# A change to a kernel

A Trainium2 kernel in Tile. Each change is traced through the code before it is run; then its result is given, and at the end why.

## The inputs

From the reference program:

~~~python
kernel_name = 'mk_gnn_preln_d1_gnn_r8_bad59f'
def setup_inputs(seed: int=0):
    np.random.seed(seed)
    _w = jnp.asarray
    def _rec_inputs():
        import jax
        import jax.numpy as jnp
        _gk = jax.random.key(seed)
        x = -0.0003713 + 1 * jax.random.normal(jax.random.fold_in(_gk, 1), (12500, 256), jnp.float32)
        src = jax.random.randint(jax.random.fold_in(_gk, 2), (200000,), 0, 12500, jnp.int32)
        dst = jnp.minimum((12500 * jax.random.uniform(jax.random.fold_in(_gk, 3), (200000,)) ** 2.0).astype(jnp.int32), 99999)
        _o = jnp.argsort(dst, stable=True)
        src = src[_o]
        dst = dst[_o]
        return (x, src, dst)
    x, src, dst = _rec_inputs()
    def _L0_gnn_setup():
        import jax, jax.numpy as jnp
        import numpy as np
        N, HID, HEADS = (6250, 256, 8)
        D = HID // HEADS
        E = 100000
        def _gnn_layer(x, edge_index, Wq, bq, Wk, bk, Wv, bv, Wskip, bskip, gamma, beta):
            n = x.shape[0]
            src, dst = (edge_index[0], edge_index[1])
            q = (x @ Wq + bq).reshape(n, HEADS, D)
            k = (x @ Wk + bk).reshape(n, HEADS, D)
            v = (x @ Wv + bv).reshape(n, HEADS, D)
            logits = jnp.einsum('ehd,ehd->eh', q[dst], k[src]) / jnp.sqrt(jnp.float32(D))
            seg_max = jax.ops.segment_max(logits, dst, num_segments=n)
            expv = jnp.exp(logits - seg_max[dst])
            denom = jax.ops.segment_sum(expv, dst, num_segments=n)
            attn = expv / denom[dst]
            agg = jax.ops.segment_sum(attn[:, :, None] * v[src], dst, num_segments=n)
            out = agg.reshape(n, HID) + (x @ Wskip + bskip)
            h = jax.nn.gelu(out, approximate=False)
            y = x + h
            mu = jnp.mean(y, axis=-1, keepdims=True)
            var = jnp.var(y, axis=-1, keepdims=True)
            return (y - mu) / jnp.sqrt(var + 1e-05) * gamma + beta
        key = jax.random.key(seed)
        ks = jax.random.split(key, 12)
        s = 0.02
        x = jax.random.normal(ks[0], (N, HID), dtype=jnp.float32)
        edge_index = jax.random.randint(ks[1], (2, E), 0, N, dtype=jnp.int64)
        Wq = jax.random.normal(ks[2], (HID, HID), dtype=jnp.float32) * s
        bq = jnp.zeros((HID,), dtype=jnp.float32)
        Wk = jax.random.normal(ks[3], (HID, HID), dtype=jnp.float32) * s
        bk = jnp.zeros((HID,), dtype=jnp.float32)
        Wv = jax.random.normal(ks[4], (HID, HID), dtype=jnp.float32) * s
        bv = jnp.zeros((HID,), dtype=jnp.float32)
        Wskip = jax.random.normal(ks[5], (HID, HID), dtype=jnp.float32) * s
        bskip = jnp.zeros((HID,), dtype=jnp.float32)
        gamma = jnp.ones((HID,), dtype=jnp.float32)
        beta = jnp.zeros((HID,), dtype=jnp.float32)
        return {'x': x, 'edge_index': edge_index, 'Wq': Wq, 'bq': bq, 'Wk': Wk, 'bk': bk, 'Wv': Wv, 'bv': bv, 'Wskip': Wskip, 'bskip': bskip, 'gamma': gamma, 'beta': beta}
    _L0_gnn_all = _L0_gnn_setup()
    _L0_gnn_in = {k: v for k, v in _L0_gnn_all.items() if k in ('Wq', 'bq', 'Wk', 'bk', 'Wv', 'bv', 'Wskip', 'bskip', 'gamma', 'beta')}
    del _L0_gnn_all
    return {'x': x, 'src': src, 'dst': dst, 'L0_gnn_Wq': _L0_gnn_in['Wq'], 'L0_gnn_bq': _L0_gnn_in['bq'], 'L0_gnn_Wk': _L0_gnn_in['Wk'], 'L0_gnn_bk': _L0_gnn_in['bk'], 'L0_gnn_Wv': _L0_gnn_in['Wv'], 'L0_gnn_bv': _L0_gnn_in['bv'], 'L0_gnn_Wskip': _L0_gnn_in['Wskip'], 'L0_gnn_bskip': _L0_gnn_in['bskip'], 'L0_gnn_gamma': _L0_gnn_in['gamma'], 'L0_gnn_beta': _L0_gnn_in['beta']}
~~~

## The kernel

This version passes the check below. Parts that the changes do not touch are left out, as marked.

~~~python
import math
from contextlib import ExitStack
import concourse.bass as bass
import concourse.tile as tile
from concourse import mybir
from concourse._compat import with_exitstack
from concourse.bass import ds
from concourse.masks import make_identity
F32 = mybir.dt.float32
BF16 = mybir.dt.bfloat16
I32 = mybir.dt.int32
AF = mybir.ActivationFunctionType
OP = mybir.AluOpType
AX = mybir.AxisListType
SP = mybir.EngineType.SP
PSUM = bass.MemoryType.PSUM
DRAM = bass.MemoryType.DRAM
P = 128
HEADS = 8
BIG = 1.0e38
OFF = 1 << 20
EPS = 1e-5
S = 8
K = 3
CH = K * P
WN = 64
PAD = 127.0
IN_RANGE = "every node's number in the tables made on the chip is clamped to the list of nodes"
@with_exitstack
def gnn_kernel(ctx: ExitStack, tc: tile.TileContext, x, src, dst, Wq, bq, Wk, bk, Wv, bv,
               Wskip, bskip, gamma, beta, out):
    nc = tc.nc
    N, HID = x.shape
    E = src.shape[0]
    D = HID // HEADS
    KC = HID // P
    SUMS = HEADS * (D + 1)
    KV = 2 * HID
    NBLK = N // P + 1
    NP = NBLK * P
    NB = next(n for n in (7, 6, 5, 4, 3, 2, 1) if NBLK % n == 0)
    assert HID % P == 0 and NP + P <= OFF and NBLK <= P and N > P
    dram = ctx.enter_context(tc.tile_pool(name="dram", bufs=1, space=DRAM))
    consts = ctx.enter_context(tc.tile_pool(name="consts", bufs=1))
    q_tab = dram.tile([NP + WN, HID], F32, name="q_tab")
    kv_tab = dram.tile([NP, KV], F32, name="kv_tab")
    st_tab = dram.tile([NP, 2], F32, name="st_tab")
    ident = consts.tile([P, P], F32, name="ident")
    make_identity(nc, ident)
# ... lines 50 to 55 left out
    def weights(t, w):
        nc.sync.dma_start(t, w.rearrange("(c p) n -> p c n", p=P))
    def rows(t, a):
        nc.scalar.dma_start(t, bass.AP(tensor=a.tensor, offset=a.offset, ap=[[0, P], [1, HID]]))
    def transposed(pool, psum, h):
        ps = psum.tile([P, KC, P], F32, name="ps_t")
        for c in range(KC):
            nc.tensor.transpose(ps[:, c, :], h[:, c * P:(c + 1) * P], ident)
        hT = pool.tile([P, KC, P], F32, name="hT")
        nc.scalar.copy(hT, ps)
        return hT
    def norm_stats(pool, t, mean, rstd):
        n = t.shape[1]
# ... lines 69 to 74 left out
        nc.scalar.activation(rstd, mv[:, :, 1], AF.Sqrt, bias=eps)
        nc.vector.reciprocal(rstd, rstd)
    def project():
        with tc.tile_pool(name="proj_c", bufs=1) as cpool, \
                tc.tile_pool(name="proj", bufs=2) as pool, \
                tc.tile_pool(name="proj_ps", bufs=2, space=PSUM) as psum:
            w_kv = cpool.tile([P, KC, 2 * HID], F32, name="w_kv")
            w_q = cpool.tile([P, KC, HID], F32, name="w_q")
            for t, w in ((w_kv[:, :, :HID], Wk), (w_kv[:, :, HID:], Wv), (w_q, Wq), (w_s, Wskip)):
                weights(t, w)
            b_kv = cpool.tile([P, 2 * HID], F32, name="b_kv")
            b_q = cpool.tile([P, HID], F32, name="b_q")
            for t, a in ((b_kv[:, :HID], bk), (b_kv[:, HID:], bv), (b_q, bq), (b_s, bskip),
                         (gam, gamma), (bet, beta)):
                rows(t, a)
            qscale = 1.0 / math.sqrt(D)
            nc.vector.tensor_scalar(b_q, b_q, qscale, None, op0=OP.mult)
            zero = cpool.tile([WN, HID], F32, name="zero")
            nc.vector.memset(zero, 0.0)
            nc.scalar.dma_start(q_tab[NP:, :], zero)
            for b0 in range(0, NBLK, NB):
                xt = pool.tile([P, NB, HID], F32, name="x_in")
                blocks = min(NB, N // P - b0)
                if blocks < NB:
                    nc.vector.memset(xt[:, blocks, :], 0.0)
                if blocks:
                    nc.sync.dma_start(xt[:, :blocks, :], x[b0 * P:(b0 + blocks) * P, :]
                                      .rearrange("(b p) d -> p b d", p=P))
                if blocks < NB and N % P:
                    nc.sync.dma_start(xt[:N % P, blocks, :], x[(b0 + blocks) * P:, :])
                mr = pool.tile([P, NB, 2], F32, name="mr")
                norm_stats(pool, xt, mr[:, :, 0], mr[:, :, 1])
                rq = pool.tile([P, NB], F32, name="rq")
                nc.vector.tensor_scalar(rq, mr[:, :, 1], qscale, None, op0=OP.mult)
                hc = pool.tile([P, NB, HID], F32, name="hc")
                for b in range(NB):
                    nc.vector.tensor_scalar(hc[:, b, :], xt[:, b, :], mr[:, b, 0:1], 0.0,
                                            op0=OP.subtract, op1=OP.max)
                qo = pool.tile([P, NB, HID], F32, name="qo")
                kvo = pool.tile([P, NB, KV], F32, name="kvo")
                for b in range(NB):
                    hT = transposed(pool, psum, hc[:, b, :])
                    ps_q = psum.tile([P, HID], F32, name="ps_q")
                    ps_kv = psum.tile([P, 2 * HID], F32, name="ps_kv")
                    for c in range(KC):
                        nc.tensor.matmul(ps_kv, hT[:, c, :], w_kv[:, c, :], start=c == 0,
                                         stop=c == KC - 1)
                    for c in range(KC):
                        nc.tensor.matmul(ps_q, hT[:, c, :], w_q[:, c, :], start=c == 0,
                                         stop=c == KC - 1)
                    rs = mr[:, b, 1:2]
                    nc.vector.scalar_tensor_tensor(kvo[:, b, :], ps_kv, rs, b_kv, op0=OP.mult,
                                                   op1=OP.add)
                    nc.vector.scalar_tensor_tensor(qo[:, b, :], ps_q, rq[:, b:b + 1], b_q,
                                                   op0=OP.mult, op1=OP.add)
# ... lines 130 to 141 stand in the diff
        nmr = pool.tile([P, n], F32, name="nmr")
        nc.vector.scalar_tensor_tensor(nmr, mr[:, :, 0], -1.0, mr[:, :, 1], op0=OP.mult,
                                       op1=OP.mult)
        for b in range(n):
            nc.scalar.activation(h[:, b, :], xt[:, b, :], AF.Relu, scale=mr[:, b, 1:2],
                                 bias=nmr[:, b:b + 1])
        for b in range(n):
            hT = transposed(pool, psum, h[:, b, :])
            ps = psum.tile([P, HID], F32, name="ps_s")
            for c in range(KC):
                nc.tensor.matmul(ps, hT[:, c, :], w_s[:, c, :], start=c == 0, stop=c == KC - 1)
            nc.vector.tensor_tensor(o[:, b, :], ps, o[:, b, :], op=OP.add)
        nc.scalar.activation(o, o, AF.Gelu)
        nc.vector.tensor_add(o, o, h)
        mean = pool.tile([P, n], F32, name="mean2")
        rstd = pool.tile([P, n], F32, name="rstd2")
        norm_stats(pool, o, mean, rstd)
        nm = pool.tile([P, n], F32, name="nm2")
        nc.vector.scalar_tensor_tensor(nm, mean, -1.0, rstd, op0=OP.mult, op1=OP.mult)
        for b in range(n):
            nc.scalar.activation(o[:, b, :], o[:, b, :], AF.Identity, scale=rstd[:, b:b + 1],
                                 bias=nm[:, b:b + 1])
        nc.vector.tensor_mul(o, o, gam[:, None, :].to_broadcast([P, n, HID]))
        nc.gpsimd.tensor_add(xt, xt, bet[:, None, :].to_broadcast([P, n, HID]))
        nc.vector.tensor_add(o, o, xt)
    LEN = -(-E // S)
    NST = -(-(LEN + LEN // 128) // (CH - 1))
    SLACK = NST * (CH - 1) - LEN
    NT = NP + P
    NSLOT = NBLK + S
    pl = ctx.enter_context(tc.tile_pool(name="plan", bufs=1))
    flag = pl.tile([1, 2], I32, name="flag")
# ... lines 174 to 180 stand in the diff
        make_plan(tc, pool, ep, psum, src, dst, N, LEN, NST, SLACK, NT, dram, ident, flag,
                  idx, d0_row, slot_row, e_tab, pen_tab)
    fits = nc.values_load(flag[0:1, 0:1], min_val=0, max_val=1)
    with tc.If(fits > 0) as branch:
        table = dram.tile([S, NT, SUMS], F32, name="table")
        walk_streams(tc, N, HID, NST, ident, idx, d0_row, e_tab, pen_tab, q_tab, kv_tab, table)
        tab = table.rearrange("s n d -> (s n) d")
        with tc.tile_pool(name="fin", bufs=2) as pool, \
                tc.tile_pool(name="fin_ps", bufs=2, space=PSUM) as psum:
            for i0 in range(0, NSLOT, 7):
                n = min(7, NSLOT - i0)
                xt = pool.tile([P, n, HID], F32, name="x_f")
                sums = pool.tile([P, n, SUMS], F32, name="sums")
                mr = pool.tile([P, n, 2], F32, name="mr_f")
                o = pool.tile([P, n, HID], F32, name="o")
                at = []
                for b in range(n):
                    node = nc.values_load(slot_row[0:1, 0, i0 + b:i0 + b + 1], engines=[SP],
                                          min_val=0, max_val=N - P,
                                          skip_runtime_bounds_check_because=IN_RANGE)
                    row = nc.values_load(slot_row[0:1, 1, i0 + b:i0 + b + 1], engines=[SP],
                                         min_val=0, max_val=S * NT - P,
                                         skip_runtime_bounds_check_because=IN_RANGE)
# ... lines 204 to 210 stand in the diff
                                          skip_runtime_bounds_check_because=IN_RANGE)
                    nc.sync.dma_start(out[ds(node, P), :], o[:, b, :])
    with branch.Else():
        gtab = dram.tile([NP + P, SUMS + HEADS], F32, name="gtab")
        walk_partitions(tc, src, dst, N, NP, HID, ident, flag, q_tab, kv_tab, gtab, dram)
        with tc.tile_pool(name="gfin", bufs=2) as pool, \
                tc.tile_pool(name="gfin_ps", bufs=2, space=PSUM) as psum:
            for b0 in range(0, NBLK, NB):
                xt = pool.tile([P, NB, HID], F32, name="x_f")
                sums = pool.tile([P, NB, SUMS], F32, name="sums")
                mr = pool.tile([P, NB, 2], F32, name="mr_f")
                o = pool.tile([P, NB, HID], F32, name="o")
                blocks = min(NB, N // P - b0)
                if blocks < NB:
                    nc.vector.memset(xt[:, blocks, :], 0.0)
                if blocks:
                    nc.sync.dma_start(xt[:, :blocks, :], x[b0 * P:(b0 + blocks) * P, :]
                                      .rearrange("(b p) d -> p b d", p=P))
                if blocks < NB and N % P:
                    nc.sync.dma_start(xt[:N % P, blocks, :], x[(b0 + blocks) * P:, :])
# ... lines 231 to 237 stand in the diff
                if blocks < NB and N % P:
                    nc.sync.dma_start(out[(b0 + blocks) * P:, :], o[:N % P, blocks, :])
def heads(a):
    return a.rearrange("p (h d) -> p h d", h=HEADS)
def mirrored(a, first, n):
    return bass.AP(tensor=a.tensor, offset=a.offset + first + n - 1, ap=[a.ap[0], [-1, n]])
def load_edges(nc, pool, a, E, C, fill, name):
    t = pool.tile([P, C], I32, name=name)
# ... lines 246 to 251 left out
def load_next(nc, pool, dst, E, C, N):
    nxt = pool.tile([P, 1], I32, name="nxt_i")
    nc.vector.memset(nxt, N)
    starts = E // C if E % C else E // C - 1
    nc.gpsimd.dma_start(nxt[:starts], bass.AP(tensor=dst.tensor, offset=dst.offset + C,
                                              ap=[[C, starts], [1, 1]]))
    return nxt
def make_plan(tc, pool, ep, psum, src, dst, N, LEN, NST, SLACK, NT, dram, ident, flag, idx, d0_row,
              slot_row, e_tab, pen_tab):
    nc = tc.nc
    E = src.shape[0]
    STEP = CH - 1
    C = -(-max(E, (S - 1) * LEN + SLACK + STEP * NST + 1) // P)
    dst_p = dram.tile([1 + P * C, 1], I32, name="dst_p")
    src_p = dram.tile([1 + P * C, 1], I32, name="src_p")
    d0_d = dram.tile([NST, S], I32, name="d0_d")
    worst = pool.tile([P, 2], F32, name="worst")
    nc.vector.memset(worst, 0.0)
    zero = ep.tile([1, 1], I32, name="zero_i")
# ... lines 271 to 278 left out
    nc.vector.tensor_tensor(d[:, :C], d[:, :C], d[:, 1:], op=OP.is_gt)
    nc.vector.tensor_reduce(worst[:, 0:1], d[:, :C], AX.X, OP.max)
# ... lines 281 to 283 left out
    hd = ep.tile([NST, S - 1, SLACK + 1], I32, name="hd")
    ld = ep.tile([NST, 1], I32, name="ld")
# ... lines 286 to 294 left out
    nc.vector.tensor_tensor(hf[:, :, 1:], hf[:, :, 1:],
                            hf[:, :, 0:1].to_broadcast([NST, S - 1, SLACK]), op=OP.is_equal)
    more = pool.tile([NST, S - 1], F32, name="more")
    nc.vector.tensor_reduce(more, hf[:, :, 1:], AX.X, OP.add)
# ... lines 299 to 301 left out
    nc.vector.memset(begin[:, S:], float(E))
# ... lines 303 to 307 left out
    nc.vector.tensor_scalar(at, begin[:, :S], step, None, op0=OP.add)
    at_i = pool.tile([NST, S], I32, name="at_i")
# ... lines 310 to 312 left out
    nc.vector.tensor_scalar(lim, lim, 1.0, None, op0=OP.add)
    dch = pool.tile([NST, S, CH + 1], I32, name="dch")
    sch = pool.tile([NST, S, CH], I32, name="sch", tag="sch")
# ... lines 316 to 322 left out
    for s in range(S):
        ps = psum.tile([P, K, NST], F32, name="ps_i")
        for j in range(K):
            nc.tensor.transpose(ps[:, j, :], sf[:, s, j * P:(j + 1) * P], ident[:NST, :NST])
        nc.vector.tensor_copy(idx[:, s], ps)
    df = pool.tile([NST, S, CH + 1], F32, name="df")
    nc.vector.tensor_copy(df[:, :, :CH], dch[:, :, :CH])
    nc.vector.tensor_copy(df[0:1, 1:, 0:1], df[0:1, 1:, 1:2])
    nc.vector.memset(df[0:1, 0:1, 0:1], 0.0)
    d0 = pool.tile([NST, S], F32, name="d0")
    nc.vector.tensor_tensor(d0, df[:, :, 0], last, op=OP.min)
    turn = pool.tile([NST, S], F32, name="turn")
    nc.vector.tensor_tensor(turn, df[:, :, CH - 1], last, op=OP.min)
    nc.vector.tensor_sub(turn, turn, d0)
    d0_i = pool.tile([NST, S], I32, name="d0_i")
    nc.vector.tensor_scalar(d0_i, d0, 0.0, float(N - 1), op0=OP.max, op1=OP.min)
# ... lines 339 to 343 left out
                   allow_small_or_imprecise_dtypes=True)
    real = sf
    nc.vector.memset(real, 1.0)
    nc.vector.tensor_tensor(real[:, :, 1:CH], slot[:, None, 1:].to_broadcast([NST, S, CH - 1]),
                            lim[:, :, None].to_broadcast([NST, S, CH - 1]), op=OP.is_lt)
    nc.vector.tensor_copy(df[:, :, 0], d0)
    dl = df[:, :, :CH]
    nc.vector.tensor_tensor(dl, dl, d0[:, :, None].to_broadcast([NST, S, CH]), op=OP.subtract)
# ... lines 352 to 358 stand in the diff
    pen = pool.tile([NST, S, CH + 1], F32, name="pen", tag="sch")
    nc.vector.memset(pen[:, :, 0:1], -BIG)
    nc.vector.memset(pen[:, :, CH:], -BIG)
    nc.vector.tensor_tensor(pen[:, :, 1:CH], dl[:, :, 1:], dl[:, :, :CH - 1], op=OP.is_equal)
    nc.vector.tensor_scalar(pen[:, :, 1:CH], pen[:, :, 1:CH], BIG, -BIG, op0=OP.mult,
# ... lines 364 to 376 stand in the diff
    sq = dch
# ... lines 378 to 385 stand in the diff
    nn = pool.tile([1, S + 1], F32, name="nn")
    nc.vector.memset(nn, float(N))
# ... lines 388 to 394 stand in the diff
    nc.vector.memset(bad[:, 2], 0.0)
    nc.vector.tensor_scalar(bad[:, 2, :S - 1], more[0:1, :], float(SLACK), None, op0=OP.is_ge)
    blk = pool.tile([1, S], I32, name="blk")
    nc.vector.tensor_scalar(blk, cnt[:, 0], float(P - 1), None, op0=OP.add)
    nc.vector.tensor_scalar(blk, blk, P.bit_length() - 1, None, op0=OP.arith_shift_right)
    nc.vector.tensor_copy(cnt[:, 1], blk)
    cum = pool.tile([1, S], F32, name="cum")
    one = pool.tile([1, S], F32, name="one")
    nc.vector.memset(one, 1.0)
    nc.vector.tensor_tensor_scan(cum, one, cnt[:, 1], 0.0, op0=OP.mult, op1=OP.add)
    M = slot_row.shape[2]
# ... lines 406 to 411 left out
    nc.vector.tensor_tensor(ge, num[:, :, None].to_broadcast(big3),
                            cum[:, None, :S - 1].to_broadcast(big3), op=OP.is_ge)
    pos = pool.tile([1, 4, M], F32, name="pos")
    nc.vector.tensor_reduce(pos[:, 0], ge, AX.X, OP.add)
    for i, w in ((1, cnt[:, 0, :S - 1]), (2, cnt[:, 1, :S - 1]), (3, cnt[:, 0, 1:])):
        nc.vector.tensor_tensor(tmp, ge, w[:, None, :].to_broadcast(big3), op=OP.mult)
        nc.vector.tensor_reduce(pos[:, i], tmp, AX.X, OP.add)
    nc.vector.tensor_sub(num, num, pos[:, 2])
    nc.vector.scalar_tensor_tensor(num, num, float(P), pos[:, 1], op0=OP.mult, op1=OP.add)
    nc.vector.tensor_scalar(pos[:, 3], pos[:, 3], cnt[:, 0, 0:1], -float(P), op0=OP.add,
                            op1=OP.add)
    nc.vector.tensor_tensor(num, num, pos[:, 3], op=OP.min)
    nc.vector.tensor_scalar(num, num, 0.0, float(N - P), op0=OP.max, op1=OP.min)
    nc.vector.tensor_copy(slot_row[:, 0], num)
    nc.vector.scalar_tensor_tensor(num, pos[:, 0], float(NT), num, op0=OP.mult, op1=OP.add)
    nc.vector.tensor_copy(slot_row[:, 1], num)
    ps = psum.tile([2, P], F32, name="ps_w")
    nc.tensor.transpose(ps, worst, ident)
    both = pool.tile([2, 1], F32, name="both")
    nc.vector.tensor_reduce(both, ps, AX.X, OP.max)
    ps1 = psum.tile([1, 2], F32, name="ps_w")
    nc.tensor.transpose(ps1, both, ident[:2, :2])
# ... lines 434 to 436 left out
    nc.vector.tensor_reduce(w2[:, 2:3], bad, AX.XY, OP.max)
    nc.vector.tensor_reduce(w2[:, 3:4], w2[:, 0:3], AX.X, OP.max)
    nc.vector.tensor_scalar(flag[:, 0:1], w2[:, 3:4], -1.0, 1.0, op0=OP.mult, op1=OP.add)
def walk_streams(tc, N, HID, NST, ident, idx, d0_row, e_tab, pen_tab, q_tab, kv_tab, table):
    nc = tc.nc
    KV = kv_tab.shape[1]
    SUMS = HID + HEADS
    D = HID // HEADS
    SH = S * HEADS
    with ExitStack() as es:
# ... lines 447 to 467 stand in the diff
            sq = np_.tile(shape, F32, name="near_s")
            nc.vector.tensor_mul(sq, n, n)
            nc.vector.tensor_copy(low_i, sq)
            nc.vector.tensor_scalar(low_i, low_i, 127, None, op0=OP.bitwise_and)
            nc.vector.tensor_copy(low, low_i)
# ... lines 473 to 480 stand in the diff
            nc.vector.tensor_scalar(acc, acc, pick[:, 1:2], None, op0=OP.add)
            for r, t in ((3, sq), (4, low)):
                nc.vector.scalar_tensor_tensor(acc, t, pick[:, r:r + 1], acc, op0=OP.mult,
# ... lines 484 to 489 stand in the diff
        work = pool_of("work", 2)
        qe_ps = pool_of("qe_ps", 2, space=PSUM)
        hot_ps = pool_of("hot_ps", 1, space=PSUM)
        xt_ps = pool_of("xt_ps", 1, space=PSUM)
        w_ps = pool_of("w_ps", 1, space=PSUM)
        ag_ps = pool_of("ag_ps", 1, space=PSUM)
        ones = one.tile([P, 1], F32, name="ones")
# ... lines 497 to 524 stand in the diff
                tensor=pen_tab.tensor, offset=pen_tab.offset + c * 2 * S * (CH + 1),
                ap=[[CH + 1, 2 * S], [0, HEADS], [1, CH + 1]]))
            qw = early.tile([P, S // 2, HID], F32, name="qw")
            for s in range(S):
                nc.sync.dma_start(qw[s % 2 * WN:(s % 2 + 1) * WN, s // 2, :],
                                  q_tab[ds(node(c, s), WN), :])
            return et, pen, qw
        def gather(c):
            kv = []
            for j in range(K):
                t = gath.tile([P, S, KV], F32, name="kv")
                for s in range(S):
                    nc.gpsimd.indirect_dma_start(
                        out=t[:, s, :], out_offset=None, in_=kv_tab[:, :],
                        in_offset=bass.IndirectOffsetOnAxis(ap=idx[:, s, j, c:c + 1], axis=0))
# ... lines 540 to 556 stand in the diff
            L = work.tile([P, K, SH], F32, name="L")
            for j in range(K):
                prod = work.tile([P, S, HID], F32, name="prod", bufs=1)
                for g in range(S // 4):
                    ps = qe_ps.tile([P, 2, 2, HID], F32, name="ps_qe")
                    for a in range(2):
                        for b in range(2):
                            r = slice(b * WN, (b + 1) * WN)
                            nc.tensor.matmul(ps[:, b, a, :], to_e[r, 2 * g + a, j * P:(j + 1) * P],
                                             qw[r, 2 * g + a, :], start=True, stop=True)
                    four = slice(4 * g, 4 * g + 4)
                    nc.vector.tensor_tensor(
                        prod[:, four, :].rearrange("p (a b) d -> p a b d", a=2),
                        ps.rearrange("p b a d -> p a b d"),
                        kv[j][:, four, :HID].rearrange("p (a b) d -> p a b d", a=2), op=OP.mult)
                nc.vector.tensor_reduce(L[:, j, :].rearrange("p (s h) -> p s h", s=S),
                                        prod.rearrange("p s (h d) -> p s h d", h=HEADS),
                                        AX.X, OP.add)
            return L
        def softmax(L, pen, top):
            xt = xt_ps.tile([P, CH], F32, name="ps_x")
            for j in range(K):
                nc.tensor.transpose(xt[:SH, j * P:(j + 1) * P], L[:, j, :], ident)
            nc.scalar.copy(xt[:SH, 0:1], top)
            X, R = xt[:SH, :], xt[SH:, :]
            M = work.tile([SH, CH], F32, name="M")
            W = work.tile([SH, CH], F32, name="W")
            nc.vector.tensor_tensor_scan(R, pen[:SH, :CH], X, -BIG, op0=OP.add, op1=OP.max)
            nc.vector.tensor_tensor_scan(mirrored(M, 0, CH), mirrored(pen[SH:, :], 1, CH),
                                         mirrored(R, 0, CH), -BIG, op0=OP.add, op1=OP.max)
            nc.vector.tensor_tensor(W, X, M, op=OP.subtract)
            nc.scalar.activation(W, W, AF.Exp)
            w = w_ps.tile([P, K, SH], F32, name="ps_w")
# ... lines 590 to 648 stand in the diff
            if c + 1 < NST:
                kvs[c + 1] = gather(c + 1)
                hots[c + 1] = one_hots(ready[c + 1][0])
            (_, pen, qw), kv, (to_e, to_n) = ready.pop(c), kvs.pop(c), hots.pop(c)
# ... lines 653 to 660 stand in the diff
    KV = kv_tab.shape[1]
    D = HID // HEADS
    SUMS = HID + HEADS
    ROW = SUMS + HEADS
    T = 8
    C = -(-E // (P * T)) * T
    NCHUNK = C // T
    NBLK = NP // P
    LASTROW = NP + P - 1
    SC = HEADS * (T + 1)
    sorted_d = dram.tile([P * C, 2], I32, name="sorted_d")
    walk = ExitStack()
    edge = walk.enter_context(tc.tile_pool(name="edge", bufs=1))
    dst_i = load_edges(nc, edge, dst, E, C, N, "dst_g")
    src_i = load_edges(nc, edge, src, E, C, 0, "src_g")
    with tc.tile_pool(name="zero", bufs=1) as pool:
        zero = pool.tile([P, 7, ROW], F32, name="zero_t")
        nc.vector.memset(zero, 0.0)
        for b0 in range(0, NBLK, 7):
            n = min(7, NBLK - b0)
            nc.scalar.dma_start(table[b0 * P:(b0 + n) * P, :].rearrange("(b p) d -> p b d", p=P),
                                zero[:, :n, :])
        first0 = pool.tile([P, ROW], F32, name="first0")
        nc.vector.memset(first0[:, :SUMS], 0.0)
        nc.vector.memset(first0[:, SUMS:], -BIG)
        nc.scalar.dma_start(table[NP:, :], first0)
    unsorted = nc.values_load(flag[0:1, 1:2], min_val=0, max_val=1)
    with tc.If(unsorted > 0):
        sort_edges(tc, src_i, dst_i, sorted_d, ident, NBLK)
    same = edge.tile([P, C], F32, name="same")
    slot = edge.tile([P, C], I32, name="slot")
    label = edge.tile([P, 2], F32, name="label")
    with tc.tile_pool(name="prep", bufs=1) as pool:
# ... lines 694 to 698 left out
        nc.vector.tensor_tensor(same[:, 1:], d[:, 1:], d[:, :C - 1], op=OP.is_equal)
        own = pool.tile([P, 1], F32, name="own")
        nc.gpsimd.iota(own, pattern=[[0, 1]], base=NP, channel_multiplier=1,
                       allow_small_or_imprecise_dtypes=True)
        nc.vector.tensor_sub(own, own, label[:, 0:1])
        first = pool.tile([P, C], F32, name="prep_f")
        nc.vector.tensor_scalar(first, d, label[:, 0:1], None, op0=OP.is_equal)
        nc.vector.scalar_tensor_tensor(d, first, own, d, op0=OP.mult, op1=OP.add)
        nc.vector.scalar_tensor_tensor(slot[:, :C - 1], same[:, 1:], float(OFF), d[:, :C - 1],
                                       op0=OP.mult, op1=OP.add)
    PEN = []
    for i in range(2):
        pen = edge.tile([P, SC + 1], F32, name=f"pen{i}")
        nc.vector.memset(pen, -BIG)
        PEN.append(pen)
    gath = walk.enter_context(tc.tile_pool(name="gath", bufs=3))
    acc = walk.enter_context(tc.tile_pool(name="acc", bufs=4))
    small = walk.enter_context(tc.tile_pool(name="small", bufs=3))
# ... lines 717 to 731 left out
    for c in range(NCHUNK):
# ... lines 733 to 735 left out
        X = small.tile([P, HEADS, T + 1], F32, name="X")
        if c:
            nc.scalar.copy(X[:, :, 0], prev_m[:, :, T])
        else:
            nc.vector.memset(X[:, :, 0], 0.0)
        nc.vector.tensor_mul(qt, qt, kvt[:, :, :HID])
        nc.vector.tensor_reduce(X[:, :, 1:].rearrange("p h t -> p t h"),
                                qt.rearrange("p t (h d) -> p t h d", h=HEADS), AX.X, OP.add)
        pen = PEN[c % 2]
        nc.scalar.activation(
            pen[:, :SC].rearrange("p (h t) -> p h t", h=HEADS)[:, :, 1:],
            same[:, None, c * T:(c + 1) * T].to_broadcast([P, HEADS, T]), AF.Copy,
            scale=BIG, bias=-BIG)
        R = small.tile([P, HEADS, T + 1], F32, name="R")
        M = small.tile([P, HEADS, T + 1], F32, name="M")
        nc.vector.tensor_tensor_scan(R.rearrange("p h t -> p (h t)"), pen[:, :SC],
                                     X.rearrange("p h t -> p (h t)"), -BIG,
                                     op0=OP.add, op1=OP.max)
        nc.vector.tensor_tensor_scan(mirrored(M, 0, SC), mirrored(pen, 1, SC), mirrored(R, 0, SC),
                                     -BIG, op0=OP.add, op1=OP.max)
        W = small.tile([P, HEADS, T + 1], F32, name="W")
        nc.vector.tensor_sub(W, X, M)
        nc.scalar.activation(W, W, AF.Exp)
        A = acc.tile([P, T + 1, ROW], F32, name="A")
        if c:
            nc.vector.tensor_mul(heads(A[:, 0, :SUMS]), heads(prev_a[:, T, :SUMS]),
                                 W[:, :, 0:1].to_broadcast([P, HEADS, D + 1]))
        else:
            nc.vector.memset(A[:, 0, :SUMS], 0.0)
        a4 = A[:, 1:, :SUMS].rearrange("p t (h d) -> p t h d", h=HEADS)
        w3 = W[:, :, 1:].rearrange("p h t -> p t h")
        nc.vector.tensor_mul(a4[:, :, :, :D],
                             kvt[:, :, HID:].rearrange("p t (h d) -> p t h d", h=HEADS),
                             w3[:, :, :, None].to_broadcast([P, T, HEADS, D]))
        nc.scalar.copy(a4[:, :, :, D], w3)
        nc.scalar.copy(A[:, 1:, SUMS:], M[:, :, 1:].rearrange("p h t -> p t h"))
        for j in range(T):
            t = c * T + j
            nc.vector.scalar_tensor_tensor(A[:, j + 1, :SUMS], A[:, j, :SUMS], same[:, t:t + 1],
                                           A[:, j + 1, :SUMS], op0=OP.mult, op1=OP.add)
            if t < C - 1:
                s = nc.gpsimd.indirect_dma_start(
                    out=table[:, :],
                    out_offset=bass.IndirectOffsetOnAxis(ap=slot[:, t:t + 1], axis=0),
                    in_=A[:, j + 1, :], in_offset=None, bounds_check=LASTROW, oob_is_err=False)
                tc.declare_no_dep(s.ins, group="rows", reason="a row of the table is written once")
                tc.add_to_no_dep_group("rows", s.ins)
                scatters.append(s)
        prev_m, prev_a = M, A
    with tc.tile_pool(name="mrg", bufs=1) as pool, \
            tc.tile_pool(name="mrg_ps", bufs=1, space=PSUM) as psum:
        firsts = pool.tile([P, ROW], F32, name="firsts")
        ld = nc.sync.dma_start(firsts, table[NP:, :])
        for s in scatters[-6 * T:]:
            tc.add_manual_dep(ld.ins, s.ins.name,
                              mybir.DependencyInfo(mybir.DependencyClass.Sync,
                                                   mybir.DependencyReason.DATA),
                              reason="all rows are in the table")
        part = (firsts, prev_a[:, T, :])
        labT = pool.tile([P, 2, P], F32, name="labT")
        ps = psum.tile([P, 2, P], F32, name="ps_lab")
        for j in range(2):
            nc.tensor.transpose(ps[:, j, :], label[:, j:j + 1].to_broadcast([P, P]), ident)
        nc.vector.tensor_copy(labT, ps)
        eq = pool.tile([P, 2, 2, P], F32, name="eq")
        for i in range(2):
            nc.vector.tensor_scalar(eq[:, i], labT, label[:, i:i + 1], None, op0=OP.is_equal)
        pen = pool.tile([P, 2, 2, P], F32, name="mpen")
        nc.vector.tensor_scalar(pen, eq, BIG, -BIG, op0=OP.mult, op1=OP.add)
        best = pool.tile([P, 2, 2, HEADS], F32, name="best")
        wide = pool.tile([P, HEADS, P], F32, name="wide")
        for j in range(2):
            mT = psum.tile([P, HEADS, P], F32, name="ps_m")
            for h in range(HEADS):
                nc.tensor.transpose(mT[:, h, :],
                                    part[j][:, SUMS + h:SUMS + h + 1].to_broadcast([P, P]), ident)
# ... lines 812 to 831 left out
        before = pool.tile([P, 2, P], F32, name="before")
# ... lines 833 to 837 left out
        nc.vector.scalar_tensor_tensor(where, prior, float(OFF), label, op0=OP.mult, op1=OP.add)
        where_i = pool.tile([P, 2], I32, name="where_i")
        nc.vector.tensor_copy(where_i, where)
        for i in range(2):
# ... lines 842 to 844 left out
            row = pool.tile([P, ROW], F32, name=f"row{i}")
# ... lines 846 to 852 left out
def sort_edges(tc, src_i, dst_i, sorted_d, ident, nblk):
    nc = tc.nc
    C = dst_i.shape[1]
    with tc.tile_pool(name="srt", bufs=1) as one, tc.tile_pool(name="srt2", bufs=2) as two, \
            tc.tile_pool(name="srt_ps", bufs=1, space=PSUM) as psum:
# ... lines 858 to 867 left out
        ones = one.tile([P, P], F32, name="ones")
# ... lines 869 to 894 left out
        ps_a = psum.tile([P, nblk], F32, name="ps_a")
        ps_b = psum.tile([P, nblk], F32, name="ps_b")
        nc.tensor.matmul(ps_a, above, base, start=True, stop=True)
        nc.tensor.matmul(ps_b, ones, base, start=True, stop=True)
# ... lines 899 to 937 left out
def kernel(**inputs):
# ... lines 939 to 945 left out
    for name in _INS:
        a = _np.ascontiguousarray(inputs[name])
        arrays[f"in_{name}_dram"] = a
        args.append(nc.dram_tensor(f"in_{name}_dram", a.shape, _mybir.dt.from_np(a.dtype),
                                   kind="ExternalInput").ap())
    args.append(nc.dram_tensor("out_0_dram", inputs['x'].shape, _mybir.dt.float32,
# ... lines 952 to 956 left out
~~~

## The check

Each version is built for the chip and then run in the instruction-level simulator with its race detector on. The run must end, and the outputs must be finite and agree with the reference within bounds. A version can fail by a data race, a semaphore race, a deadlock, NaN or inf, wrong values, a read of memory that it has not written, or a refusal by the build. The simulator fills memory that was never written with NaN and refuses most reads of bytes that still belong to an earlier tile. Tile gives a tile its slot at its first write; tiles of one tag take their slots in the order in which the code first writes them, while other ready work may be reordered; a deadlock over slots is found when the kernel is built. The race detector takes semaphore waits and drains, with what follows from them, as order. Queue order serves between TensorE's matmuls and transposes, except in the row-tile case below; on another engine it does not order a compute instruction's write after an earlier compute instruction's read, whatever the distance. It also counts as data races, when nothing orders them, two engines on one PSUM bank and 32-partition quadrant, reads included; two matmuls from different row tiles of one tiling mode into one bank and quadrant; and two Pool instructions in which different Q7 cores both read or both write the same 16 partitions, the cores being counted from each operand's start partition. A wait on an engine's compute instruction covers its earlier compute instructions. Most reads of SBUF or PSUM bytes last written under another tensor's name are refused, padding included.

## Change 1, to the kernel above

~~~diff
--- before.py
+++ after.py
@@ -130,12 +130,11 @@
                 for tab, t in ((q_tab, qo), (kv_tab, kvo), (st_tab, mr)):
                     nc.sync.dma_start(tab[b0 * P:(b0 + NB) * P, :]
                                       .rearrange("(b p) d -> p b d", p=P), t)
-    def finish(pool, psum, n, xt, sums, mr, o):
-        s4 = sums.rearrange("p b (h d) -> p b h d", h=HEADS)
+    def finish(pool, psum, n, xt, sums, weights, mr, o):
         den = pool.tile([P, n, HEADS], F32, name="den")
-        nc.vector.tensor_scalar(den, s4[:, :, :, D], 1e-30, None, op0=OP.max)
+        nc.vector.tensor_scalar(den, weights, 1e-30, None, op0=OP.max)
         nc.vector.reciprocal(den, den)
-        nc.vector.tensor_mul(o.rearrange("p b (h d) -> p b h d", h=HEADS), s4[:, :, :, :D],
+        nc.vector.tensor_mul(o.rearrange("p b (h d) -> p b h d", h=HEADS), sums,
                              den[:, :, :, None].to_broadcast([P, n, HEADS, D]))
         nc.gpsimd.tensor_add(o, o, b_s[:, None, :].to_broadcast([P, n, HID]))
         h = pool.tile([P, n, HID], F32, name="h")
@@ -174,7 +173,7 @@
     idx = pl.tile([P, S, K, NST], I32, name="idx")
     d0_row = pl.tile([1, NST * S], I32, name="d0_row")
     slot_row = pl.tile([1, 2, NSLOT], I32, name="slot_row")
-    e_tab = dram.tile([NST, 5 * S, CH + 1], BF16, name="e_tab")
+    e_tab = dram.tile([NST, 6 * S, CH], BF16, name="e_tab")
     pen_tab = dram.tile([NST, 2, S, CH + 1], F32, name="pen_tab")
     with tc.tile_pool(name="pln", bufs=1) as pool, tc.tile_pool(name="pln_e", bufs=1) as ep,             tc.tile_pool(name="pln_ps", bufs=1, space=PSUM) as psum:
         project()
@@ -204,7 +203,9 @@
                     nc.sync.dma_start(xt[:, b, :], x[ds(node, P), :])
                     nc.sync.dma_start(sums[:, b, :], tab[ds(row, P), :])
                     nc.sync.dma_start(mr[:, b, :], st_tab[ds(node, P), :])
-                finish(pool, psum, n, xt, sums, mr, o)
+                finish(pool, psum, n, xt,
+                       sums[:, :, :HID].rearrange("p b (h d) -> p b h d", h=HEADS),
+                       sums[:, :, HID:], mr, o)
                 for b in range(n):
                     node = nc.values_load(slot_row[0:1, 0, i0 + b:i0 + b + 1], engines=[SP],
                                           min_val=0, max_val=N - P,
@@ -231,7 +232,8 @@
                 for t, tab, w in ((sums, gtab, SUMS), (mr, st_tab, 2)):
                     nc.sync.dma_start(t, tab[b0 * P:(b0 + NB) * P, :w]
                                       .rearrange("(b p) d -> p b d", p=P))
-                finish(pool, psum, NB, xt, sums, mr, o)
+                s4 = sums.rearrange("p b (h d) -> p b h d", h=HEADS)
+                finish(pool, psum, NB, xt, s4[:, :, :, :D], s4[:, :, :, D], mr, o)
                 if blocks:
                     nc.sync.dma_start(out[b0 * P:(b0 + blocks) * P, :]
                                       .rearrange("(b p) d -> p b d", p=P), o[:, :blocks, :])
@@ -352,7 +354,7 @@
     nc.vector.tensor_mul(dl, dl, real[:, :, :CH])
     far = pool.tile([NST, 1], F32, name="far")
     nc.vector.tensor_reduce(far, dl, AX.XY, OP.max)
-    nc.vector.tensor_scalar(worst[:NST, 1:2], far, float(WN), None, op0=OP.is_ge)
+    nc.vector.tensor_scalar(worst[:NST, 1:2], far, float(WN - 1), None, op0=OP.is_ge)
     nc.vector.tensor_scalar(real, real, -PAD, PAD, op0=OP.mult, op1=OP.add)
     nc.vector.tensor_add(dl, dl, real[:, :, :CH])
     nc.vector.tensor_scalar(dl, dl, 0.0, PAD, op0=OP.max, op1=OP.min)
@@ -364,13 +366,14 @@
                             op1=OP.add)
     for i in range(2):
         nc.sync.dma_start(pen_tab[:, i], pen)
-    nc.vector.memset(df[:, :, 0:1], PAD)
-    nc.vector.tensor_copy(df[:, :, CH:], turn[:, :, None])
     def row(r, make):
-        t = pool.tile([NST, S, CH + 1], BF16, name="row5", bufs=2)
+        t = pool.tile([NST, S, CH], BF16, name="row5", bufs=2)
         make(t)
         nc.sync.dma_start(e_tab[:, r * S:(r + 1) * S, :], t)
-    row(2, lambda t: nc.vector.tensor_copy(t, df))
+    row(5, lambda t: nc.vector.tensor_tensor(t, dl, turn[:, :, None].to_broadcast([NST, S, CH]),
+                                             op=OP.is_equal))
+    nc.vector.memset(df[:, :, CH:], 0.0)
+    row(2, lambda t: nc.vector.tensor_copy(t, dl))
     row(3, lambda t: nc.vector.memset(t, 1.0))
     row(4, lambda t: nc.vector.memset(t, 1.0))
     nc.vector.tensor_mul(real, df, df)
@@ -378,8 +381,8 @@
     nc.vector.tensor_copy(sq, real)
     nc.vector.tensor_scalar(sq, sq, 127, None, op0=OP.bitwise_and)
     nc.vector.tensor_copy(df, sq)
-    row(1, lambda t: nc.vector.tensor_copy(t, df))
-    row(0, lambda t: nc.vector.tensor_tensor(t, real, df, op=OP.subtract))
+    row(1, lambda t: nc.vector.tensor_copy(t, dl))
+    row(0, lambda t: nc.vector.tensor_tensor(t, real[:, :, :CH], dl, op=OP.subtract))
     line = pool.tile([1, 2, S], F32, name="line")
     nc.vector.tensor_copy(line[:, 0, :], d0_row[:, :S])
     nc.vector.tensor_copy(line[:, 1, :], d0_row[:, (NST - 1) * S:])
@@ -388,7 +391,7 @@
     nc.vector.tensor_copy(nn[:, :S], line[:, 0, :])
     bad = pool.tile([1, 3, S], F32, name="bad")
     nc.vector.tensor_sub(bad[:, 0], nn[:, 1:], line[:, 1, :])
-    nc.vector.tensor_scalar(bad[:, 0], bad[:, 0], float(WN), None, op0=OP.is_gt)
+    nc.vector.tensor_scalar(bad[:, 0], bad[:, 0], float(WN - 1), None, op0=OP.is_gt)
     cnt = pool.tile([1, 2, S], F32, name="cnt")
     nc.vector.tensor_sub(cnt[:, 0], nn[:, 1:], nn[:, :S])
     nc.vector.tensor_scalar(bad[:, 1], cnt[:, 0], float(P), None, op0=OP.is_lt)
@@ -447,21 +450,22 @@
         def pool_of(name, bufs, **kw):
             return es.enter_context(tc.tile_pool(name=name, bufs=bufs, **kw))
         one = pool_of("wk1", 1)
-        near = one.tile([5 * S, S, WN], BF16, name="near")
+        near = one.tile([6 * S, S, WN], BF16, name="near")
+        near_n = one.tile([6 * S, S, WN], BF16, name="near_n")
         with tc.tile_pool(name="near", bufs=1) as np_:
-            shape = [5 * S, S, WN]
-            n = np_.tile(shape, F32, name="near_n")
+            shape = [6 * S, S, WN]
+            n = np_.tile(shape, F32, name="near_m")
             nc.gpsimd.iota(n, pattern=[[0, S], [1, WN]], base=0, channel_multiplier=0,
                            allow_small_or_imprecise_dtypes=True)
             grp = np_.tile(shape, F32, name="near_g")
             nc.gpsimd.iota(grp, pattern=[[1, S], [0, WN]], base=0, channel_multiplier=0,
                            allow_small_or_imprecise_dtypes=True)
-            pi = np_.tile([5 * S, 2], I32, name="near_p")
+            pi = np_.tile([6 * S, 2], I32, name="near_p")
             nc.gpsimd.iota(pi, pattern=[[0, 2]], base=0, channel_multiplier=1)
             nc.vector.tensor_scalar(pi[:, 0:1], pi[:, 0:1], S - 1, None, op0=OP.bitwise_and)
             nc.vector.tensor_scalar(pi[:, 1:2], pi[:, 1:2], S.bit_length() - 1, None,
                                     op0=OP.arith_shift_right)
-            pf = np_.tile([5 * S, 2], F32, name="near_f")
+            pf = np_.tile([6 * S, 2], F32, name="near_f")
             nc.vector.tensor_copy(pf, pi)
             low = np_.tile(shape, F32, name="near_l")
             low_i = np_.tile(shape, I32, name="near_i")
@@ -473,8 +477,8 @@
             nc.vector.tensor_sub(sq, sq, low)
             nc.vector.tensor_scalar(n, n, -2.0, None, op0=OP.mult)
             acc = np_.tile(shape, F32, name="near_a")
-            pick = np_.tile([5 * S, 5], F32, name="near_k")
-            for r in range(5):
+            pick = np_.tile([6 * S, 6], F32, name="near_k")
+            for r in range(6):
                 nc.vector.tensor_scalar(pick[:, r:r + 1], pf[:, 1:2], float(r), None,
                                         op0=OP.is_equal)
             nc.vector.tensor_scalar(acc, n, pick[:, 2:3], pick[:, 0:1], op0=OP.mult, op1=OP.add)
@@ -484,6 +488,10 @@
                                                op1=OP.add)
             nc.vector.tensor_scalar(grp, grp, pf[:, 0:1], None, op0=OP.is_equal)
             nc.vector.tensor_mul(near, acc, grp)
+            nc.vector.tensor_copy(near_n, near)
+            nc.vector.tensor_sub(pick[:, 3:4], pick[:, 3:4], pick[:, 5:6])
+            nc.vector.tensor_scalar(near_n[:, :, WN - 1:], grp[:, :, WN - 1:], pick[:, 3:4], None,
+                                    op0=OP.mult)
         gath = pool_of("gath", 6)
         early = pool_of("early", 3)
         hot = pool_of("hot", 2)
@@ -497,28 +505,17 @@
         nc.vector.memset(ones, 1.0)
         low0 = one.tile([SH, 1], F32, name="low0")
         nc.vector.memset(low0, -BIG)
-        own = one.tile([P, S // 2, S], F32, name="own")
-        of_s = one.tile([SH, S], F32, name="of_s")
-        of_h = one.tile([SH, HEADS], F32, name="of_h")
-        to_0 = one.tile([S, S // 2, P], F32, name="to_0")
-        nc.vector.memset(own, 0.0)
-        nc.vector.memset(to_0, 0.0)
-        for s in range(S):
-            nc.vector.memset(own[s % 2 * WN:(s % 2 + 1) * WN, s // 2, s:s + 1], 1.0)
-        nc.vector.tensor_reduce(of_s, ident[:SH, :SH].rearrange("p (s h) -> p s h", s=S), AX.X,
-                                OP.add)
-        nc.vector.tensor_reduce(of_h, ident[:SH, :SH].rearrange("p (s h) -> p h s", s=S), AX.X,
-                                OP.add)
-        for b in range(2):
-            nc.vector.tensor_copy(
-                to_0[:, :, b * WN],
-                ident[:S, :S].rearrange("p (i b) -> p i b", b=2)[:, :, b])
+        wden = []
+        for i in range(2):
+            t = one.tile([P, S, HEADS], F32, name=f"wden{i}")
+            nc.vector.memset(t, 1.0)
+            wden.append(t)
         def node(c, s):
             k = c * S + s
             return nc.values_load(d0_row[0:1, k:k + 1], engines=[SP], min_val=0, max_val=N - 1,
                                   skip_runtime_bounds_check_because=IN_RANGE)
         def prefetch(c):
-            et = early.tile([5 * S, CH + 1], BF16, name="et")
+            et = early.tile([6 * S, CH], BF16, name="et")
             nc.sync.dma_start(et, e_tab[c])
             pen = early.tile([P, CH + 1], F32, name="pen")
             nc.sync.dma_start(pen, bass.AP(
@@ -540,17 +537,16 @@
                 kv.append(t)
             return kv
         def one_hots(et):
-            to_e = hot.tile([P, S // 2, CH + 1], F32, name="to_e")
+            to_e = hot.tile([P, S // 2, CH], F32, name="to_e")
             to_n = hot.tile([P, K, S * WN], F32, name="to_n")
-            flat = near.rearrange("p s n -> p (s n)")
+            flat, flat_n = (t.rearrange("p s n -> p (s n)") for t in (near, near_n))
             for i in range(S // 2):
                 ps = hot_ps.tile([P, S * WN], F32, name="ps_hot")
-                nc.tensor.matmul(ps[:, :CH + 1], flat[:, i * P:(i + 1) * P], et, start=True,
-                                 stop=True)
-                nc.scalar.activation(to_e[:, i, :], ps[:, :CH + 1], AF.Relu, scale=-1.0, bias=ones)
+                nc.tensor.matmul(ps[:, :CH], flat[:, i * P:(i + 1) * P], et, start=True, stop=True)
+                nc.scalar.activation(to_e[:, i, :], ps[:, :CH], AF.Relu, scale=-1.0, bias=ones)
             for j in range(K):
                 ps = hot_ps.tile([P, S * WN], F32, name="ps_hot")
-                nc.tensor.matmul(ps, et[:, j * P:(j + 1) * P], flat, start=True, stop=True)
+                nc.tensor.matmul(ps, et[:, j * P:(j + 1) * P], flat_n, start=True, stop=True)
                 nc.scalar.activation(to_n[:, j, :], ps, AF.Relu, scale=-1.0, bias=ones)
             return to_e, to_n
         def logits(kv, qw, to_e):
@@ -590,59 +586,44 @@
             for j in range(K):
                 nc.tensor.transpose(w[:, j, :], W[:, j * P:(j + 1) * P], ident[:SH, :SH])
             return w, W, M
-        def carried(W, rows):
-            wm = work.tile([SH, HEADS], F32, name="wm")
-            nc.scalar.activation(wm, of_h, AF.Copy, scale=W[:, 0:1])
-            ps = w_ps.tile([S, HEADS], F32, name="ps_w")
-            nc.tensor.matmul(ps, of_s, wm, start=True, stop=True)
-            t = work.tile([S, SUMS], F32, name="going")
-            nc.vector.tensor_tensor(heads(t), heads(rows),
-                                    ps[:, :, None].to_broadcast([S, HEADS, SUMS // HEADS]),
-                                    op=OP.mult)
-            return t
-        def add_up(c, kv, w, to_e, to_n, going):
+        def add_up(c, kv, nxt, w, to_n):
             vw = []
             for j in range(K):
-                t = work.tile([P, S, HEADS, D + 1], F32, name="vw", bufs=K)
+                t = work.tile([P, S, SUMS], F32, name="vw", bufs=K)
                 wj = w[:, j, :].rearrange("p (s h) -> p s h", s=S)
                 nc.vector.tensor_tensor(
-                    t[:, :, :, :D], wj[:, :, :, None].to_broadcast([P, S, HEADS, D]),
+                    t[:, :, :HID].rearrange("p s (h d) -> p s h d", h=HEADS),
+                    wj[:, :, :, None].to_broadcast([P, S, HEADS, D]),
                     kv[j][:, :, HID:].rearrange("p s (h d) -> p s h d", h=HEADS), op=OP.mult)
-                nc.scalar.copy(t[:, :, :, D], wj)
-                vw.append(t.rearrange("p s h d -> p s (h d)"))
-            turn = work.tile([P, S // 2, S], F32, name="turn")
-            nc.vector.tensor_tensor(turn, own, to_e[:, :, CH:].to_broadcast([P, S // 2, S]),
-                                    op=OP.mult)
-            done = []
+                if j == 0:
+                    nc.vector.tensor_tensor(t[:, :, HID:], wj, wden[c % 2], op=OP.mult)
+                else:
+                    nc.scalar.copy(t[:, :, HID:], wj)
+                vw.append(t)
+            sums = work.tile([P, S // 2, SUMS], F32, name="sums_w")
             for i in range(S // 2):
                 ps = ag_ps.tile([P, SUMS], F32, name="ps_a")
-                if going is not None:
-                    nc.tensor.matmul(ps, to_0[:, i, :], going, start=True, stop=False,
-                                     skip_group_check=True)
                 for j in range(K):
                     for b in range(2):
                         s = 2 * i + b
                         nc.tensor.matmul(ps[b * WN:(b + 1) * WN, :],
                                          to_n[:, j, s * WN:(s + 1) * WN], vw[j][:, s, :],
-                                         start=j == 0 and going is None, stop=j == K - 1,
-                                         skip_group_check=True)
-                sums = work.tile([P, SUMS], F32, name="sums_w", bufs=5)
-                nc.scalar.copy(sums, ps)
-                done.append(sums)
+                                         start=j == 0, stop=j == K - 1, skip_group_check=True)
+                nc.scalar.copy(sums[:, i, :], ps)
                 for b in range(2):
-                    nc.sync.dma_start(table[2 * i + b, ds(node(c, 2 * i + b), WN), :],
-                                      sums[b * WN:(b + 1) * WN, :])
-            ps = ag_ps.tile([P, SUMS], F32, name="ps_a")
-            for i in range(S // 2):
-                nc.tensor.matmul(ps[:S, :], turn[:, i, :], done[i], start=i == 0,
-                                 stop=i == S // 2 - 1)
-            rows = work.tile([S, SUMS], F32, name="rows")
-            nc.scalar.copy(rows, ps[:S, :])
-            return rows
-        top, rows = low0, None
+                    nc.sync.dma_start(table[2 * i + b, ds(node(c, 2 * i + b), WN - 1), :],
+                                      sums[b * WN:(b + 1) * WN - 1, i, :])
+            if nxt is not None:
+                for b in range(2):
+                    r = (b + 1) * WN - 1
+                    nc.scalar.dma_start(nxt[0:1, b::2, HID:], sums[r:r + 1, :, :HID])
+                    nc.scalar.dma_start(wden[(c + 1) % 2][0:1, b::2, :], sums[r:r + 1, :, HID:])
+        top = low0
         ready = {c: prefetch(c) for c in range(2)}
         kvs = {0: gather(0)}
         hots = {0: one_hots(ready[0][0])}
+        nc.vector.memset(kvs[0][0][0:1, :, HID:], 0.0)
+        nc.vector.memset(wden[0][0:1], 0.0)
         for c in range(NST):
             if c + 2 < NST:
                 ready[c + 2] = prefetch(c + 2)
@@ -653,8 +634,7 @@
             L = logits(kv, qw, to_e)
             w, W, M = softmax(L, pen, top)
             top = M[:, CH - 1:]
-            going = None if rows is None else carried(W, rows)
-            rows = add_up(c, kv, w, to_e, to_n, going)
+            add_up(c, kv, kvs[c + 1][0] if c + 1 < NST else None, w, to_n)
 def walk_partitions(tc, src, dst, N, NP, HID, ident, flag, q_tab, kv_tab, table, dram):
     nc = tc.nc
     E = src.shape[0]
~~~

### Trace

1. The hunks, in order.
 - `finish` takes separate numerator and `weights` views; both callers change.
 - `e_tab` becomes [66, 48, 384] BF16, with a sixth row group.
 - The `far` and `bad` limits drop from 64 to 63.
 - Rows 2, 1, 0 are stored from `dl`; row 5 is new; `df[:, :, CH:]` is set to 0, and slot 0 is no longer set to PAD.
 - `near` grows to 48 partitions; `near_n` is new; `pick` has six columns.
 - `own`, `of_s`, `of_h`, `to_0` and `carried` go; `wden0` and `wden1` come.
 - `one_hots` loses column CH and uses `flat_n` for `to_n`.
 - `add_up` writes 63 table rows and sends row 63 or 127 of `sums` by DMA into `nxt` and `wden`.

2. Constants: E = 200000, LEN = 25000, CH = 384, STEP = 383. NST = ceil(25195/383) = 66 and SLACK = 278. NBLK = 98. HID = 256, SUMS = 264. The last chunk of a stream holds 105 new edges.

3. `finish`: the new `vw` layout puts 256 numerators first and then 8 weights. The stream caller passes `sums[:, :, :HID]` split into (h d) and `sums[:, :, HID:]`, shape [P, n, 8], equal to `den`. The Else caller keeps the interleaved layout through `s4`. The parameter hides the helper `weights`, which `finish` never calls. Layout and reader agree in both branches.

4. Is slot 0 of `dl` defined? `tensor_copy(df[:, :, 0], d0)` and the subtraction give 0. `real` is 1 in slot 0, since only 1:CH is rewritten; the product is 0, then -127 + 127 = 0 is added. Slot 0 therefore has offset 0. Column CH of `df` is written by the memset before `tensor_mul(real, df, df)`. Row 5 is built before `df` takes the low parts, as row 2 is. `tensor_copy(df, sq)` then makes `dl` the low part, and row 0 is square minus low, at most 126 * 128, exact in BF16. All stored row shapes are [66, 8, 384].

5. `near` for row group 5: every printed `acc` term picks r = 0, 2, 1, 3 or 4, so its rows are 0 and `to_e` ignores group 5. In `near_n`, column 63 becomes grp * (pick3 - pick5): +1 for group 3, -1 for group 5, 0 elsewhere. Against table rows of ones and of `is_equal`, the matmul gives 1 - m, and Relu(1 - (1 - m)) = m. Column 63 of `to_n` is thus 1 exactly for slots at the turn node. `near_n` columns 0 to 62 come from `tensor_copy(near_n, near)`. No byte is missing.

6. Does the carry mean the same sum as before? Chunk c slot 383 is the same edge as chunk c+1 slot 0. Row 63 sums all slots whose offset equals `turn`, slot 0 included if the node never changed. In chunk c+1 that vector replaces v in slot 0, its denominators sit in `wden`, and `w` for slot 0 is exp(top - M0). The product is the old `carried` term, landing at offset 0 through `to_n`. The logit of slot 0 may now be nonzero, yet `nc.scalar.copy(xt[:SH, 0:1], top)` overwrites it before the scans.

7. Ends of the walk. Chunk 0: `top` is -BIG; v and `wden[0]` in partition 0 are 0, so weight 1 or 0 times 0 adds nothing. The state -BIG - BIG = -2e38 stays finite in fp32. Middle, c = 30: `nxt` is `kvs[31][0]`, `wden[1]` is written and `wden[0]` read. c = 65: `nxt` is None and no write is made. Pads have offset 127; `turn` is at most `last` - d0, a few dozen here, so pads do not match. After the stream's edges end, d0 is the last node, turn is 0 and slot 0 alone is carried with weight 1. Where `last` has no edge, no slot matches and zero is carried, which is that node's sum. The lines forming `last` are left out; both readings work.

8. Coverage: each chunk writes offsets 0 to 62. `far >= 63` diverts anything wider, and `nn - d0_last > 63` diverts an uncovered tail. A difference of 63 needs offsets 0 to 62, just covered. At the sparse end there are 8 edges per node, so 383 edges span about 48 nodes with a spread near 2.5; 63 is far off. If it were exceeded, Else computes the result. Source `sums[b * WN:(b + 1) * WN - 1, i, :]` is [63, 264], matching `ds(node, 63)`.

9. The carry DMAs: `nxt[0:1, b::2, HID:]` is [1, 4, 256], streams b, b+2, b+4, b+6; source `sums[r:r+1, :, :HID]` is [1, 4, 256] with i = 0..3 and s = 2i + b. The denominators are [1, 4, 8] on both sides. Partition 63 or 127 to partition 0 is a move that DMA can make, with no cast on the scalar queue. The stepped slice leaves dim 0 alone and keeps the last dim contiguous.

10. Is the overwrite ordered after the gather? Both go through the same tile, `kvs[c+1][0]`: the eight indirect writes, then the carry write, then the `vw` read. DMAs through shared engines are unordered by themselves, as the Trainium skill's DMA page says, so completion waits are needed; the framework derives these from the tile accesses, with no opt-out declared here. The chunk 0 memset follows its gather in the same way. `wden[(c+1) % 2]` was last read in chunk c-1, a tracked write after read.

11. Deadlock: `gath` has 6 slots, 3 for c and 3 for c+1. `gather(c+1)` needs those of c-1, whose last reader was `add_up(c-1)`. The carry write waits for that gather and for `sums`, both traced earlier. `sums_w` has 2 slots freed by finished DMAs. No wait points forward.

12. PSUM: `ps_a` halves 0-63 and 64-127 each start at j = 0, and `first_mm` clears only the written quadrants, by the Trainium skill's PSUM page. These are column tiles with full K = 128, not row tiles. The first pair's open group is not cleared by the second. The new multiply reads one PSUM operand, `wj`, and one SBUF operand. ScalarE copies and VectorE reads of the `ps_w` bank remain under the framework's bank tracking.

13. Space: `sums_w` goes from 5 * 1056 = 5280 to 2 * 4224 = 8448 bytes; `near_n` adds 1024 and `wden` 512. Removed `to_0` (2048), `going` and `rows` (4224) and the small tiles exceed that growth. `carried` leaves its `ps_w` use as well, so PSUM does not grow.

14. Weighing: the riskiest new access is the DMA into slot 0 of an already gathered tile, closed by shared-tile dependencies and by step 6's algebra. The remaining doubt is builder acceptance of `b::2` and unseen lines. The forecast is that the run ends with matching values.

Verdict before the run: it passes the check (chance of passing: 85 in 100).

### Result

The version passed the check. It also gave the right result on a Trainium2 chip.

## Why change 1 passed

A near version read memory that it had not written, or went out of bounds:

~~~text
RuntimeError: Attempt to read data for sbuf tensor df_2060 (id: 250) accessed memory that's partially uninitialized
~~~

From that version to this one:

~~~diff
--- before.py
+++ after.py
@@ -373,4 +373,5 @@
     row(5, lambda t: nc.vector.tensor_tensor(t, dl, turn[:, :, None].to_broadcast([NST, S, CH]),
                                              op=OP.is_equal))
+    nc.vector.memset(df[:, :, CH:], 0.0)
     row(2, lambda t: nc.vector.tensor_copy(t, dl))
     row(3, lambda t: nc.vector.memset(t, 1.0))
~~~

`df` is created as [66, 8, 385], while only `df[:, :, :CH]` is filled from `dch`; slot 0 and the view `dl` also stay below column CH. In the kernel before the change, `nc.vector.tensor_copy(df[:, :, CH:], turn[:, :, None])` wrote column 384. This change removes that copy, because the turn row becomes row 5, but keeps `nc.vector.tensor_mul(real, df, df)`, which reads all 385 columns. The new `nc.vector.memset(df[:, :, CH:], 0.0)` stands ahead of that multiply and supplies the bytes.

The near version differs only by that memset, and its message reports a read of `df_2060` as "partially uninitialized". The message does not name the instruction; it is likely the multiply, the first printed read of the whole tile. The stored rows never use column 384: row 0 takes `real[:, :, :CH]`, and rows 1, 2 and 5 take `dl`. The line therefore makes the read legal without altering stored values. The rule, that every byte such a multiply reads must first be written, comes from the stated check and the message.

The other large risk is the carry DMA into `nxt[0:1, b::2, HID:]`. It writes the same tile that `gather` filled and `vw` later reads, so Tile orders these by the tile's accesses. Both the simulator and the chip gave right results for this version.

The trace in hindsight. The forecast was right. Step 4 decided it: it names the memset of column CH as the write ahead of `tensor_mul(real, df, df)`, which is the line the near version lacks. The recount gives 66 chunks, a slack of 278, 4704 bytes of growth in step 13 against 6272 removed. Step 2's "105 new edges" assumes a stream of exactly 25000 edges, while the lines that shift `begin` are left out. Step 7 rests on the left-out lines for `last`. The pass settles step 14's doubt over the builder's acceptance of `b::2`.

To carry over. When a change narrows what is stored from a tile and drops the write to its last column, check each remaining instruction that still reads the full tile for who writes that column first.
